# A change to a kernel

A Trainium2 kernel in raw Bass. Each change is traced through the code before it is run; then its result is given, and at the end why.

## The inputs

From the reference program:

~~~python
kernel_name = 'mk_adj_ffn_d4_adj_r2_d029d0'
~~~

The reference program's inputs, by name, type and shape:

~~~text
x: float32 [32, 256, 128]
adj: float32 [256, 256]
L0_gnn_W1: float32 [128, 128]
L0_gnn_b1: float32 [128]
L0_gnn_W2: float32 [128, 128]
L0_gnn_b2: float32 [128]
L0_ffn_gate_w: float32 [128, 8]
L0_ffn_gate_b: float32 [8]
L0_ffn_W1: float32 [8, 128, 256]
L0_ffn_b1: float32 [8, 256]
L0_ffn_W2: float32 [8, 256, 128]
L0_ffn_b2: float32 [8, 128]
L1_gnn_W1: float32 [256, 128]
L1_gnn_b1: float32 [256]
L1_gnn_g1: float32 [256]
L1_gnn_be1: float32 [256]
L1_gnn_W2: float32 [128, 256]
L1_gnn_b2: float32 [128]
L1_gnn_g2: float32 [128]
L1_gnn_be2: float32 [128]
L1_ffn_W_gat: float32 [128, 16]
L1_ffn_att_src: float32 [4, 4]
L1_ffn_att_dst: float32 [4, 4]
L1_ffn_b_gat: float32 [16]
L1_ffn_ln_gamma: float32 [16]
L1_ffn_ln_beta: float32 [16]
L1_ffn_W1: float32 [4, 128, 256]
L1_ffn_b1: float32 [4, 256]
L1_ffn_W2: float32 [4, 256, 128]
L1_ffn_b2: float32 [4, 128]
L1_ffn_edge_index: int32 [2, 524288]
L2_gnn_Wg0: float32 [128, 128]
L2_gnn_bg0: float32 [128]
L2_gnn_Wg1: float32 [128, 128]
L2_gnn_bg1: float32 [128]
L2_gnn_Wih: float32 [4, 512, 128]
L2_gnn_Whh: float32 [4, 512, 128]
L2_gnn_bih: float32 [4, 512]
L2_gnn_bhh: float32 [4, 512]
L2_ffn_router_w1: float32 [128, 64]
L2_ffn_router_b1: float32 [64]
L2_ffn_router_w2: float32 [64, 6]
L2_ffn_router_b2: float32 [6]
L2_ffn_expert_w1: float32 [6, 128, 128]
L2_ffn_expert_b1: float32 [6, 128]
L2_ffn_expert_w2: float32 [6, 128, 128]
L2_ffn_expert_b2: float32 [6, 128]
L2_ffn_expert_w3: float32 [6, 128, 128]
L2_ffn_expert_b3: float32 [6, 128]
L3_gnn_W_lin: float32 [128, 128]
L3_gnn_W_val: float32 [128, 128]
L3_gnn_a: float32 [4, 32]
L3_gnn_W_out: float32 [128, 128]
L3_gnn_src: int32 [256]
L3_gnn_dst: int32 [256]
L3_ffn_Wg: float32 [128, 8]
L3_ffn_bg: float32 [8]
L3_ffn_bias: float32 [8]
L3_ffn_W1: float32 [8, 128, 256]
L3_ffn_b1: float32 [8, 256]
L3_ffn_W2: float32 [8, 256, 128]
L3_ffn_b2: float32 [8, 128]
~~~

## The kernel

This version passes the check below. Parts that the changes do not touch are left out, as marked.

~~~python
from contextlib import ExitStack
import numpy as np
import concourse.bass as bass
from concourse import mybir
P = 128
B, N, D = 32, 256, 128
HALF = N // P
TOK = B * N
T = TOK // P
GRP = 4
NG = T // GRP
COLS = GRP * P
# ... lines 13 to 26 left out
    def free(self, ins):
        self.n += 1
        ins.then_inc(self.sem, 1)
# ... lines 30 to 48 left out
def setup_constants(nc, g, s):
# ... lines 50 to 57 left out
    with Scope(nc, "const") as c:
        (zeroed, made) = c.sems("zeroed", "made")
        with nc.Block() as block:
            @block.gpsimd
            def _(pool):
                nc.gpsimd.memset(g.ident[:, :], 0.0).then_inc(zeroed, 1)
                nc.gpsimd.memset(g.ones[:, :], 1.0).then_inc(zeroed, 1)
                nc.gpsimd.memset(g.eps5[:, :], 1e-5).then_inc(zeroed, 1)
                nc.gpsimd.memset(g.zero1[:, :], 0.0).then_inc(zeroed, 1)
                pool.wait_ge(zeroed, 4)
# ... lines 68 to 97 left out
def layer_norm(nc, g, tag, xn, xnT, loads=()):
    on_dve = (0, 1) if xnT is None else (0, 1, 2)
    on_act = tuple(k for k in range(GRP) if k not in on_dve)
    with Scope(nc, tag) as s:
# ... lines 102 to 108 left out
        stats_done, aggr_done, std_done, dve_step, norm_ready, dve_xn, act_xn, transposed, copied, loaded = s.sems(
            "stats_done", "aggr_done", "std_done", "dve_step", "norm_ready", "dve_xn", "act_xn", "transposed", "copied", "loaded")
        def target(t):
            return ring[:, (t // GRP) % 2, t % GRP, :] if xn is None else xn[:, t, :]
        with nc.Block() as block:
# ... lines 114 to 139 left out
            def _(act):
# ... lines 141 to 143 left out
                for i in range(NG + 1):
                    if i < NG:
                        if xn is None and i >= 2:
                            act.wait_ge(transposed, i - 1)
                        for k in on_act:
                            t = i * GRP + k
                            nc.scalar.activation(target(t), g.x[:, t, :], ACT.Identity, bias=nmr[:, t:t + 1],
                                                 scale=rstd[:, t:t + 1]).then_inc(act_xn, 1)
                    if xnT is not None and i >= 1:
                        act.wait_ge(transposed, i)
                        nc.scalar.activation(xnT[:, bass.ts(i - 1, COLS)], tp[:, (i - 1) % 2, :], ACT.Copy).then_inc(copied, 1)
# ... lines 155 to 178 left out
def gates(nc, g, tag, xnT, E, kind, b2, router=None, score_bias=None, router2=None, scores=None):
    with Scope(nc, tag) as s:
# ... lines 181 to 202 left out
        with nc.Block() as block:
# ... lines 204 to 244 left out
            def _(act):
# ... lines 246 to 260 left out
                for i in range(NG):
# ... lines 262 to 264 left out
                    nc.scalar.activation(gT[0:E, i % 2, :], pr[0:E, i % 2, :], ACT.Copy).then_inc(gt_copied, 1)
# ... lines 266 to 306 left out
        py = s.ps("py", [P, 2, GRP, P])
# ... lines 308 to 385 left out
        py = s.ps("py", [P, 2, GRP, P])
# ... lines 387 to 444 left out
def transpose_blocks(nc, g, tag, jobs):
    with Scope(nc, tag) as s:
        tp = s.ps("tp", [P, 2, COLS])
        turned, copied = s.sems("turned", "copied")
        with nc.Block() as block:
# ... lines 450 to 457 left out
            def _(act):
                for n, (dst, src) in enumerate(jobs):
                    act.wait_ge(turned, n + 1)
                    q, p = dst.shape
                    nc.scalar.activation(dst, tp[0:q, n % 2, 0:p], ACT.Copy).then_inc(copied, 1)
# ... lines 463 to 568 left out
def batch_norm(nc, g, tag, chunks, gamma, beta, func):
    M = len(chunks)
    with Scope(nc, tag) as s:
# ... lines 572 to 576 left out
        stats_done, aggr_done, std_done, dve_step, affine_ready, applied = s.sems(
            "stats_done", "aggr_done", "std_done", "dve_step", "affine_ready", "applied")
        with nc.Block() as block:
# ... lines 580 to 594 left out
            def _(act):
# ... lines 596 to 598 left out
                for m in range(M):
                    for i in range(NG // 4):
                        y = chunks[m][:, bass.ts(i, 4 * COLS)]
                        nc.scalar.activation(y, y, func, bias=sh[:, m:m + 1], scale=sc[:, m:m + 1]).then_inc(applied, 1)
# ... lines 603 to 616 left out
def normal_adjacency(nc, g, tag, AhT):
    with Scope(nc, tag) as s:
# ... lines 619 to 624 left out
        dve_step, deg_done, root_done, diag_done, row_done = s.sems("dve_step", "deg_done", "root_done", "diag_done", "row_done")
        with nc.Block() as block:
            @block.vector
            def _(dve):
# ... lines 629 to 637 left out
                dve.wait_ge(root_done, 1)
# ... lines 639 to 647 left out
            def _(act):
                act.wait_ge(deg_done, 1)
                nc.scalar.activation(dinv[:, :], dinv[:, :], ACT.Sqrt).then_inc(root_done, 1)
# ... lines 651 to 665 left out
        gates_mm, gates_act, cell_done, tanh_done, state_done, dve_step = s.sems(
            "gates_mm", "gates_act", "cell_done", "tanh_done", "state_done", "dve_step")
# ... lines 668 to 786 left out
def leaky(nc, link, out, z, slope=0.2):
    link(nc.vector.scalar_tensor_tensor(out, z, slope, z, ALU.mult, ALU.max))
def gat_scores(nc, g, tag, xnT, W_gat, att_src, att_dst, b_gat, ln_g, ln_b, edges, scores):
# ... lines 790 to 797 left out
    with Scope(nc, tag) as s:
# ... lines 799 to 1083 left out
        with Scope(nc, tag + "f") as f:
# ... lines 1085 to 1091 left out
            with nc.Block() as block:
# ... lines 1093 to 1097 left out
                def _(act):
                    act.wait_ge(root_in, 1)
                    nc.scalar.activation(v[:, :], v[:, :], ACT.Sqrt, bias=g.eps5[:, :], scale=1.0 / HE).then_inc(root_out, 1)
# ... lines 1101 to 1137 left out
def edge_attention(nc, g, tag, W_lin, W_val, a, W_out, src, dst):
# ... lines 1139 to 1141 left out
    with Scope(nc, tag) as s:
# ... lines 1143 to 1151 left out
        both = s.sb("both", [P, HALF, E])
# ... lines 1153 to 1156 left out
        with Scope(nc, tag + "i") as k:
# ... lines 1158 to 1166 left out
            loaded, zeroed, dve_step, hot_done, gathered, log_in, log_out, amat_loaded, place_done, sorted_done = k.sems(
                "loaded", "zeroed", "dve_step", "hot_done", "gathered", "log_in", "log_out", "amat_loaded", "place_done", "sorted_done")
            with nc.Block() as block:
                @block.sync
                def _(sp):
# ... lines 1172 to 1176 left out
                    sp.wait_ge(zeroed, 1)
# ... lines 1178 to 1181 left out
                def _(dve):
                    link = Chain(dve, dve_step)
                    nc.vector.memset(amat[:, :], 0.0).then_inc(zeroed, 1)
# ... lines 1185 to 1242 left out
        aggregate_T(nc, g, tag + "a0", xn, both, zT, ACT.Copy)
        linear_T(nc, g, tag + "l0", [zT[:, :]], [WT[:, 0, :]], [qT[:, :]], ACT.Identity, g.zero1[:, :])
        aggregate_T(nc, g, tag + "a1", xn, hot_n[:, 1, :, :], zT, ACT.Copy)
# ... lines 1246 to 1249 left out
        with Scope(nc, tag + "m") as k:
# ... lines 1251 to 1261 left out
            (dve_step, leaky_done, dots_done, sc_done, turned, exp_in, exp_out, ex_turned, ex_copied, sum_done,
             loop_step) = k.sems("dve_step", "leaky_done", "dots_done", "sc_done", "turned", "exp_in", "exp_out",
                                 "ex_turned", "ex_copied", "sum_done", "loop_step")
            with nc.Block() as block:
                @block.vector
                def _(dve):
# ... lines 1268 to 1271 left out
                    dve.wait_ge(dots_done, 1)
# ... lines 1273 to 1300 left out
                def _(pe):
# ... lines 1302 to 1305 left out
                    last.then_inc(dots_done, 1)
# ... lines 1307 to 1320 left out
        aggregate_T(nc, g, tag + "a2", vals, hot_e[:, 0, :, :], zT, ACT.Copy)
# ... lines 1322 to 1326 left out
LARGE = 2.0 ** 50
def laplacian(nc, g, tag, Bm):
    with Scope(nc, tag) as s:
        tmp = s.sb("tmp", [P, HALF, N])
        deg = s.sb("deg", [P, HALF])
        dinv = s.sb("dinv", [P, HALF])
        pos = s.sb("pos", [P, HALF])
        half = s.sb("half", [P, HALF])
        drow = s.ps("drow", [P, N])
        dve_step, deg_done, root_done, diag_done, row_done = s.sems("dve_step", "deg_done", "root_done", "diag_done", "row_done")
        with nc.Block() as block:
            @block.vector
            def _(dve):
                link = Chain(dve, dve_step)
                degrees(nc, g, link, deg, g.adj, g.adjT, tmp)
                link(nc.vector.tensor_scalar(pos[:, :], deg[:, :], 0.0, None, ALU.is_gt))
                link(nc.vector.tensor_scalar(dinv[:, :], deg[:, :], 1e-30, None, ALU.max))
                link(nc.vector.reciprocal(dinv[:, :], dinv[:, :]))
                dve.sem_inc(deg_done, 1)
                dve.wait_ge(root_done, 1)
                link(nc.vector.tensor_tensor(half[:, :], dinv[:, :], dinv[:, :], ALU.mult))
                link(nc.vector.tensor_tensor(half[:, :], half[:, :], deg[:, :], ALU.mult))
                link(nc.vector.tensor_scalar(half[:, :], half[:, :], -0.5, 1.5, ALU.mult, ALU.add))
                link(nc.vector.tensor_tensor(dinv[:, :], dinv[:, :], half[:, :], ALU.mult))
                link(nc.vector.tensor_tensor(dinv[:, :], dinv[:, :], pos[:, :], ALU.mult))
                for h in range(HALF):
                    nc.vector.tensor_scalar(tmp[:, h, 0:P], g.ident[:, :], dinv[:, h:h + 1], None,
                                            ALU.mult).then_inc(diag_done, 1)
                link(nc.vector.tensor_tensor(Bm[:, :, :], g.adj[:, :, :], g.adjT[:, :, :], ALU.add))
                link(nc.vector.tensor_scalar(Bm[:, :, :], Bm[:, :, :], -0.5, None, ALU.mult))
                for h in range(HALF):
                    d = Bm[:, h, bass.ts(h, P)]
                    link(nc.vector.scalar_tensor_tensor(d, g.ident[:, :], deg[:, h:h + 1], d, ALU.mult, ALU.add))
                    link(nc.vector.tensor_scalar(Bm[:, h, :], Bm[:, h, :], dinv[:, h:h + 1], None, ALU.mult))
                dve.wait_ge(row_done, 1)
                link(nc.vector.tensor_tensor(Bm[:, :, :], Bm[:, :, :],
                                             drow[:, :].unsqueeze(1).to_broadcast([P, HALF, N]), ALU.mult))
                for h in range(HALF):
                    d = Bm[:, h, bass.ts(h, P)]
                    link(nc.vector.tensor_tensor(d, d, g.ident[:, :], ALU.subtract))
            @block.scalar
            def _(act):
                act.wait_ge(deg_done, 1)
                nc.scalar.activation(dinv[:, :], dinv[:, :], ACT.Sqrt).then_inc(root_done, 1)
            @block.tensor
            def _(pe):
                pe.wait_ge(diag_done, HALF)
                for h in range(HALF):
                    last = nc.tensor.matmul(drow[:, bass.ts(h, P)], g.ones[:, :], tmp[:, h, 0:P], start=True, stop=True)
                last.then_inc(row_done, 1)
def tridiagonalise(nc, g, tag, Bm, As, VV, dL, eL):
    STRIP = 32
    LAST = N - 2
    starts = list(range(0, LAST, STRIP))
    with Scope(nc, tag) as s:
        below = s.sb("below", [P, HALF, N])
        eye = s.sb("eye", [P, HALF, N])
        Z = s.sb("Z", [P, 2, HALF, 2 + 2 * STRIP])
        Zs = s.sb("Zs", [P, HALF, 2 * STRIP])
        ZT = s.sb("ZT", [2 * STRIP, 2, N])
        ya = s.sb("ya", [P, HALF, N, 2])
        junk = s.sb("junk", [P, 2, HALF, 2 * STRIP])
        corr = s.sb("corr", [P, HALF])
        y = s.sb("y", [P, HALF])
        yn = s.sb("yn", [P, HALF])
        base = s.sb("base", [P, HALF])
        vnm = s.sb("vnm", [P, HALF])
        NB = s.sb("NB", [P, N])
        V1 = s.sb("V1", [P, N])
        KV = s.sb("KV", [P, N])
        KK = s.sb("KK", [P, N])
        VA = s.sb("VA", [P, N])
        pick = s.sb("pick", [P, HALF, N])
        names = ["sgn", "al2", "root", "t1", "t2", "t3", "nk", "nkh", "kb", "c1", "g1", "g"]
        row = s.sb("row", [P, len(names)])
        w = {n: row[:, k:k + 1] for k, n in enumerate(names)}
        dots = s.ps("dots", [P, 512])
        own = s.ps("own", [P, 512])
        prod = s.ps("prod", [P, 512])
        late = s.ps("late", [P, 512])
# ... lines 1407 to 1415 stand in the diff
            return (0, 1) if i + 1 < P else (1,)
        def strip_of(i):
            return i // STRIP
        with nc.Block() as block:
            @block.gpsimd
            def _(pool):
                for m in (below, eye):
                    nc.gpsimd.memset(m[:, :, :], 1.0).then_inc(zeroed, 1)
                pool.wait_ge(zeroed, 2)
                for m, op in ((below, ALU.is_gt), (eye, ALU.is_equal)):
                    nc.gpsimd.affine_select(out=m[:, :, :], in_=m[:, :, :], compare_op=op, fill=0.0, base=0,
                                            pattern=[[P, HALF], [-1, N]], channel_multiplier=1).then_inc(masks, 1)
            @block.tensor
            def _(pe):
                pe.wait_ge(init, 1)
                for i in range(LAST):
                    b, J, hs = strip_of(i) % 2, i % STRIP, halves(i)
                    r, h1 = i + 1, (i + 1) // P
                    pe.wait_ge(x_set, i + 1)
                    pe.wait_ge(w_set, i)
                    if J == 0 and i > 0:
                        pe.wait_ge(applied, strip_of(i))
                    for h in hs:
                        last = nc.tensor.matmul(dots[:, 0:1 + 2 * J], Z[:, b, h, 0:1].to_broadcast([P, P]), Z[:, b, h, 0:1 + 2 * J],
                                                start=(h == hs[0]), stop=(h == 1))
                    last.then_inc(dots_done, 1)
                    nc.tensor.matmul(own[:, 0:1 + 2 * J], eye[:, h1, r:r + 1].to_broadcast([P, P]), Z[:, b, h1, 0:1 + 2 * J],
                                     start=True, stop=True).then_inc(own_done, 1)
                    for m in hs:
                        for h in hs:
                            last = nc.tensor.matmul(prod[:, m:m + 1], As[:, h, bass.ts(m, P)], Z[:, b, h, 0:1],
                                                    start=(h == hs[0]), stop=(h == 1))
                    last.then_inc(prod_done, 1)
                    pe.wait_ge(late_in, i + 1)
                    if i > 0:
                        pe.wait_ge(va_kept, i)
                    for h in hs:
                        last = nc.tensor.matmul(late[:, 0:2], Z[:, b, h, 1 + 2 * J:2 + 2 * J].to_broadcast([P, P]), ya[:, h, r, :],
                                                start=(h == hs[0]), stop=(h == 1))
                    last.then_inc(late_done, 1)
                    if J == STRIP - 1 and i + 1 < LAST:
                        k = strip_of(i)
                        nh = halves(i + 1)
                        pe.wait_ge(swapped, k + 1)
                        if k > 0:
                            pe.wait_ge(turned_kept, k)
                        for h in nh:
                            nc.tensor.transpose(turned[:, 0, bass.ts(h, P)], Z[:, b, h, 1:1 + 2 * STRIP], g.ident[:, :])
                            last = nc.tensor.transpose(turned[:, 1, bass.ts(h, P)], Zs[:, h, :], g.ident[:, :])
                        last.then_inc(turned_done, 1)
                        pe.wait_ge(turned_kept, k + 1)
                        c0 = nh[0] * P
                        for m in nh:
                            last = nc.tensor.matmul(rank[:, m, c0:], ZT[:, 1, bass.ts(m, P)], ZT[:, 0, c0:], start=True, stop=True)
                        last.then_inc(rank_done, 1)
                J, b = LAST % STRIP, strip_of(LAST) % 2
                pe.wait_ge(x_set, LAST + 1)
                pe.wait_ge(w_set, LAST)
                nc.tensor.matmul(own[:, 0:1 + 2 * J], eye[:, 1, N - 1:N].to_broadcast([P, P]), Z[:, b, 1, 0:1 + 2 * J],
                                 start=True, stop=True).then_inc(own_done, 1)
                pe.wait_ge(picked, 1)
                for h in range(HALF):
                    last = nc.tensor.matmul(diag_row[:, :], g.ones[:, :], pick[:, h, :], start=(h == 0), stop=(h == 1))
                last.then_inc(diag_done, 1)
            @block.scalar
            def _(act):
# ... lines 1482 to 1488 stand in the diff
                        top = min(i + 1, P - 1) - k * STRIP
                        if top > 0:
                            nc.scalar.activation(VV[:, 0, k * STRIP:k * STRIP + top], Z[:, k % 2, 0, 1:2 * top:2], ACT.Copy)
                        nc.scalar.activation(VV[:, 1, k * STRIP:i + 1], Z[:, k % 2, 1, 1:2 + 2 * J:2], ACT.Copy).then_inc(kept, 1)
                    if J == STRIP - 1 and i + 1 < LAST:
                        c0 = halves(i + 1)[0] * P
                        act.wait_ge(turned_done, k + 1)
                        nc.scalar.activation(ZT[:, :, c0:], turned[:, :, c0:], ACT.Copy).then_inc(turned_kept, 1)
            @block.vector
            def _(dve):
                tt, ts, stt = nc.vector.tensor_tensor, nc.vector.tensor_scalar, nc.vector.scalar_tensor_tensor
                link = Chain(dve, dve_step)
                dve.wait_ge(masks, 2)
                link.free(nc.vector.memset(VV[:, :, :], 0.0))
                link.free(nc.vector.memset(ya[:, :, :, :], 0.0))
                link.free(nc.vector.memset(NB[:, :], 0.0))
                link.free(nc.vector.memset(pick[:, :, :], 0.0))
                link.free(nc.vector.tensor_copy(As[:, :, :], Bm[:, :, :]))
                link(tt(Z[:, 0, :, 0], Bm[:, :, 0], below[:, :, 0], ALU.mult))
                dve.sem_inc(x_set, 1)
                dve.sem_inc(init, 1)
                def column(h, r, b, J):
                    pairs = Z[:, b, h, 1:1 + 2 * J].rearrange("p (j t) -> p j t", t=2)
                    by_row = own[:, 1:1 + 2 * J].rearrange("p (j t) -> p j t", t=2)[:, :, ::-1]
                    return nc.vector.tensor_tensor_reduce(
                        out=junk[:, 0, h, 0:2 * J].rearrange("p (j t) -> p j t", t=2), in0=pairs, in1=by_row, scale=1.0,
                        scalar=As[:, h, r:r + 1], op0=ALU.mult, op1=ALU.add, accum_out=ya[:, h, r, 1:2])
                for i in range(LAST):
                    k, J, hs = strip_of(i), i % STRIP, halves(i)
                    b, nb_next = k % 2, strip_of(i + 1) % 2
                    h0, r = hs[0], i + 1
                    x, v, wv = (Z[:, b, h0:, n] for n in (0, 1 + 2 * J, 2 + 2 * J))
                    at = slice(i, i + 1)
                    dve.wait_ge(root_done, i + 1)
                    if J > 0:
                        for h in hs:
                            pairs = Z[:, b, h, 1:1 + 2 * J].rearrange("p (j t) -> p j t", t=2)
                            by_dot = dots[:, 1:1 + 2 * J].rearrange("p (j t) -> p j t", t=2)[:, :, ::-1]
                            link.free(nc.vector.tensor_tensor_reduce(
                                out=junk[:, 1, h, 0:2 * J].rearrange("p (j t) -> p j t", t=2), in0=pairs, in1=by_dot, scale=1.0,
                                scalar=0.0, op0=ALU.mult, op1=ALU.add, accum_out=corr[:, h:h + 1]))
                    corr_at = link.n
                    dve.wait_ge(own_done, i + 1)
                    link.free(ts(w["sgn"], own[:, 0:1], 0.0, 2.0, ALU.is_ge, ALU.mult))
                    sgn_at = link.n
                    link.free(ts(w["al2"], own[:, 0:1], 2.0, None, ALU.mult))
                    if J > 0:
                        for h in hs:
                            link.free(column(h, r, b, J))
                    else:
                        link.free(nc.vector.tensor_copy(ya[:, h0:, r, 1], As[:, h0:, r]))
                    column_at = link.n
                    dve.wait_ge(dve_step, sgn_at)
                    link(stt(NB[:, at], w["sgn"], -1.0, w["root"], ALU.add, ALU.mult))
                    link.free(stt(v, eye[:, h0:, r], NB[:, at], x, ALU.mult, ALU.add))
                    v_at = link.n
                    link.free(tt(w["t1"], w["al2"], NB[:, at], ALU.add))
                    link.free(tt(V1[:, at], own[:, 0:1], NB[:, at], ALU.add))
                    dve.wait_ge(prod_done, i + 1)
                    if J > 0:
                        dve.wait_ge(dve_step, corr_at)
                        link.free(tt(ya[:, h0:, r, 0], prod[:, h0:HALF], corr[:, h0:], ALU.add))
                    else:
                        link.free(nc.vector.tensor_copy(ya[:, h0:, r, 0], prod[:, h0:HALF]))
                    dve.wait_ge(dve_step, link.n)
                    dve.sem_inc(late_in, 1)
                    link(stt(w["t2"], w["t1"], NB[:, at], dots[:, 0:1], ALU.mult, ALU.add))
                    link.free(stt(y[:, h0:], ya[:, h0:, r, 1], NB[:, at], ya[:, h0:, r, 0], ALU.mult, ALU.add))
# ... lines 1557 to 1568 stand in the diff
                    link.free(ts(w["kb"], KV[:, at], NB[:, at], 1.0, ALU.mult, ALU.add))
                    dve.wait_ge(dve_step, base_at)
                    link.free(tt(base[:, h0:], base[:, h0:], below[:, h0:, r], ALU.mult))
                    dve.wait_ge(dve_step, link.n)
                    dve.wait_ge(late_done, i + 1)
                    link.free(tt(w["g1"], late[:, 1:2], w["kb"], ALU.mult))
                    g1_at = link.n
                    link.free(tt(w["c1"], late[:, 1:2], NB[:, at], ALU.mult))
                    c1_at = link.n
                    dve.wait_ge(dve_step, g1_at)
# ... lines 1579 to 1584 stand in the diff
                    if J == STRIP - 1 and k > 0:
                        dve.wait_ge(kept, k)
                        dve.wait_ge(turned_done, k)
                    stt(Z[:, nb_next, h0:, 0], vnm[:, h0:], w["g"], base[:, h0:], ALU.mult, ALU.add).then_inc(x_set, 1)
                    dve.wait_ge(dve_step, kk_at)
                    stt(wv, v, KK[:, at], yn[:, h0:], ALU.mult, ALU.add).then_inc(w_set, 1)
                    if J == STRIP - 1 and i + 1 < LAST:
                        nh = halves(i + 1)
                        dve.wait_ge(w_set, i + 1)
                        if k > 0:
                            dve.wait_ge(turned_done, k)
                        link(nc.vector.tensor_copy(Zs[:, nh[0]:, :].rearrange("p h (j t) -> p h j t", t=2),
                                                   Z[:, b, nh[0]:, 1:1 + 2 * STRIP].rearrange("p h (j t) -> p h j t", t=2)[:, :, :, ::-1]))
                        dve.sem_inc(swapped, 1)
                        dve.wait_ge(rank_done, k + 1)
                        c0 = nh[0] * P
                        for m in nh:
                            link.free(tt(As[:, m, c0:], As[:, m, c0:], rank[:, m, c0:], ALU.add))
                        dve.wait_ge(dve_step, link.n)
                        dve.sem_inc(applied, 1)
                J, b = LAST % STRIP, strip_of(LAST) % 2
                dve.wait_ge(own_done, LAST + 1)
                link.free(column(1, N - 1, b, J))
                link.free(ts(NB[:, LAST:LAST + 1], own[:, 0:1], -1.0, None, ALU.mult))
                dve.wait_ge(va_kept, LAST)
                dve.wait_ge(dve_step, link.n)
                link.free(tt(pick[:, :, 1:N], ya[:, :, 1:N, 1], eye[:, :, 1:N], ALU.mult))
                link(tt(pick[:, :, 0:1], Bm[:, :, 0:1], eye[:, :, 0:1], ALU.mult))
                dve.sem_inc(picked, 1)
                span = slice(0, LAST)
                link.free(tt(KV[:, span], KV[:, span], VA[:, span], ALU.mult))
                link(tt(V1[:, span], V1[:, span], V1[:, span], ALU.mult))
                link(tt(KK[:, span], KK[:, span], V1[:, span], ALU.mult))
                link(tt(KV[:, span], KV[:, span], KK[:, span], ALU.add))
                dve.wait_ge(diag_done, 1)
                link.free(nc.vector.tensor_copy(dL[:, 0, :], diag_row[:, :]))
                link(ts(eL[:, 0, :], NB[:, :], -1.0, None, ALU.mult))
                link(stt(dL[:, 0, 1:N - 1], KV[:, span], 2.0, dL[:, 0, 1:N - 1], ALU.mult, ALU.add))
def apply_reflections(nc, g, tag, VV, X):
    SQUARINGS = 7
    with Scope(nc, tag) as s:
        VT = s.sb("VT", [P, HALF, N])
        L = s.sb("L", [P, HALF, P])
        LT = s.sb("LT", [P, HALF, P])
        R = s.sb("R", [P, HALF, P])
        low = s.sb("low", [P, P])
        G = s.sb("G", [P, HALF, P])
        tmp = s.sb("tmp", [P, HALF, P])
        tau = s.sb("tau", [P, HALF])
        ntau = s.sb("ntau", [P, HALF])
        W = s.sb("W", [P, N])
        pa = s.ps("pa", [P, 512])
        pb = s.ps("pb", [P, 512])
        pc = s.ps("pc", [P, 512])
        transpose_blocks(nc, g, tag + "t", [(VT[:, b, bass.ts(a, P)], VV[:, a, bass.ts(b, P)]) for a in range(HALF) for b in range(HALF)])
        mm_done, dve_step, low_done, ready = s.sems("mm_done", "dve_step", "low_done", "ready")
        with nc.Block() as block:
            @block.gpsimd
            def _(pool):
                nc.gpsimd.affine_select(out=low[:, :], in_=g.ones[:, :], compare_op=ALU.is_gt, fill=0.0, base=0,
                                        pattern=[[-1, P]], channel_multiplier=1).then_inc(low_done, 1)
            @block.tensor
            def _(pe):
                for b in range(HALF):
                    for h in range(HALF):
                        last = nc.tensor.matmul(pa[:, bass.ts(b, P)], VV[:, h, bass.ts(b, P)], VV[:, h, bass.ts(b, P)],
                                                start=(h == 0), stop=(h == 1))
                last.then_inc(mm_done, 1)
                pe.wait_ge(ready, 1)
                for b in range(HALF):
                    last = nc.tensor.transpose(pb[:, bass.ts(b, P)], L[:, b, :], g.ident[:, :])
                last.then_inc(mm_done, 1)
                for k in range(SQUARINGS - 1):
                    pe.wait_ge(ready, 2 + k)
                    for b in range(HALF):
                        nc.tensor.matmul(pa[:, bass.ts(b, P)], LT[:, b, :], L[:, b, :], start=True, stop=True)
                        nc.tensor.matmul(pb[:, bass.ts(b, P)], L[:, b, :], LT[:, b, :], start=True, stop=True)
                        last = nc.tensor.matmul(pc[:, bass.ts(b, P)], LT[:, b, :], R[:, b, :], start=True, stop=True)
                    last.then_inc(mm_done, 1)
                pe.wait_ge(ready, SQUARINGS + 1)
# ... lines 1665 to 1728 left out
        (dve_step,) = s.sems("dve_step")
# ... lines 1730 to 1744 left out
def eigenvalues(nc, g, tag, dL, eL, lam):
# ... lines 1746 to 1756 left out
    with Scope(nc, tag) as s:
# ... lines 1758 to 1794 left out
         under_set, total_done) = s.sems("dve_step", "kk_done", "coeffs_set", "shifts_set", "scaled", "rows", "a_rows", "signed",
# ... lines 1796 to 1799 left out
        with nc.Block() as block:
# ... lines 1801 to 1809 left out
            def _(act):
# ... lines 1811 to 1815 left out
                for turn in range(PASSES):
# ... lines 1817 to 1819 left out
                    nc.scalar.activation(sg[:, 0:2, :], m[:, (turn * nruns) % 2, 1, :].unsqueeze(1).to_broadcast([P, 2, W]), ACT.Sign,
                                         scale=2.0 ** 60, bias=tiny[:, :]).then_inc(signed, 1)
                    coefficients(turn, 1, 0, RUNS[1])
                    for n, (c, a, b) in enumerate(groups):
                        act.wait_ge(rows, turn * (M - 1) + top[n] - 1)
                        nc.scalar.activation(sg[:, first[c] + a + 1:first[c] + b + 1, :],
                                             m[:, (turn * nruns + c) % 2, a + 2:b + 2, :], ACT.Sign,
                                             scale=2.0 ** 60, bias=tiny[:, :]).then_inc(signed, 1)
# ... lines 1828 to 1964 left out
def eigenvectors(nc, g, tag, dL, eL, lam, V):
# ... lines 1966 to 1970 left out
    with Scope(nc, tag) as s:
# ... lines 1972 to 2012 left out
         norm_out) = s.sems("dve_step", "pivot_step", "squares", "ne2_set", "nl_set", "filled", "top_in", "top_out", "rte_in",
                            "rte_out", "root_in", "root_out", "norm_in", "norm_out")
        with nc.Block() as block:
# ... lines 2016 to 2032 left out
            def _(act):
# ... lines 2034 to 2039 left out
                for L in range(L5):
                    for c in range(HALF):
                        for a, d in enumerate((dL[:, L, :], dL[:, L, ::-1])):
                            nc.scalar.activation(q[:, :, a, L, c], d, ACT.Identity, scale=LARGE, bias=nl[:, c:c + 1]).then_inc(filled, 1)
# ... lines 2044 to 2247 left out
        mm_done, copied, dve_step = s.sems("mm_done", "copied", "dve_step")
# ... lines 2249 to 2333 left out
def spectral_layer(nc, g, w):
    with Scope(nc, "l0g") as s:
# ... lines 2336 to 2345 left out
        aggregate_T(nc, g, "l0g_in", xn, U, aT, ACT.Copy)
# ... lines 2347 to 2359 left out
def batch_norm_layer(nc, g, w):
    n = "L1_gnn_"
    with Scope(nc, "l1g") as s:
# ... lines 2363 to 2374 left out
        aggregate_T(nc, g, "l1g_agg", xn, AhT, aggT, ACT.Copy)
        y = s.sb("y", [P, 2, TOK])
        halves = [y[:, 0, :], y[:, 1, :]]
        linear_T(nc, g, "l1g_1", [aggT[:, :]], [W1T[:, :]], halves, ACT.Identity, v["b1"][:, :])
        batch_norm(nc, g, "l1g_n1", halves, v["g1"][:, :], v["be1"][:, :], ACT.Relu)
        linear_T(nc, g, "l1g_2", halves, [W2T[:, 0, :], W2T[:, 1, :]], [aggT[:, :]], ACT.Identity, v["b2"][:, :])
# ... lines 2381 to 2483 left out
~~~

## The check

Each version is built for the chip and then run in the instruction-level simulator with its race detector on. The run must end, and the outputs must be finite and agree with the reference within bounds. A version can fail by a data race, a semaphore race, a deadlock, NaN or inf, wrong values, a read of memory that it has not written, or a refusal by the build. The simulator fills memory that was never written with NaN and refuses most reads of bytes that still belong to an earlier tile.

## Change 1, to the kernel above

~~~diff
--- before.py
+++ after.py
@@ -1407,9 +1407,9 @@
         turned = s.ps("turned", [2 * STRIP, 2, N])
         rank = s.ps("rank", [P, HALF, N])
         diag_row = s.ps("diag_row", [P, N])
-        (masks, zeroed, init, dve_step, x_set, w_set, dots_done, own_done, prod_done, root_done, va_set, late_in, late_done, va_kept,
+        (nk_set, act_step, masks, zeroed, init, dve_step, x_set, w_set, dots_done, own_done, prod_done, root_done, va_set, late_in, late_done, va_kept,
          swapped, turned_done, turned_kept, rank_done, applied, kept, picked, diag_done) = s.sems(
-            "masks", "zeroed", "init", "dve_step", "x_set", "w_set", "dots_done", "own_done", "prod_done", "root_done", "va_set",
+            "nk_set", "act_step", "masks", "zeroed", "init", "dve_step", "x_set", "w_set", "dots_done", "own_done", "prod_done", "root_done", "va_set",
             "late_in", "late_done", "va_kept", "swapped", "turned_done", "turned_kept", "rank_done", "applied", "kept", "picked",
             "diag_done")
         def halves(i):
@@ -1482,7 +1482,11 @@
                 for i in range(LAST):
                     act.wait_ge(dots_done, i + 1)
                     nc.scalar.activation(w["root"], dots[:, 0:1], ACT.Sqrt).then_inc(root_done, 1)
-                    act.wait_ge(w_set, i + 1)
+                    h0 = halves(i)[0]
+                    act.wait_ge(nk_set, i + 1)
+                    nc.scalar.activation(yn[:, h0:], y[:, h0:], ACT.Copy, scale=w["nk"]).then_inc(act_step, 1)
+                    nc.scalar.activation(w["nkh"], w["nk"], ACT.Square, scale=0.5 ** 0.5).then_inc(act_step, 1)
+                    act.wait_ge(late_done, i + 1)
                     nc.scalar.activation(VA[:, i:i + 1], late[:, 1:2], ACT.Copy).then_inc(va_kept, 1)
                     J, k = i % STRIP, strip_of(i)
                     if J == STRIP - 1 or i == LAST - 1:
@@ -1557,12 +1561,13 @@
                     y_at = link.n
                     link.free(ts(w["t3"], w["t2"], 1e-30, -0.5, ALU.max, ALU.mult))
                     dve.wait_ge(dve_step, link.n)
+                    if i > 0:
+                        dve.wait_ge(act_step, 2 * i)
                     link(nc.vector.reciprocal(w["nk"], w["t3"]))
+                    dve.sem_inc(nk_set, 1)
                     link.free(tt(KV[:, at], w["nk"], V1[:, at], ALU.mult))
                     kv_at = link.n
                     link.free(stt(vnm[:, h0:], v, w["nk"], below[:, h0:, r], ALU.mult, ALU.mult))
-                    link.free(stt(w["nkh"], w["nk"], 0.5, w["nk"], ALU.mult, ALU.mult))
-                    link.free(ts(yn[:, h0:], y[:, h0:], w["nk"], None, ALU.mult))
                     dve.wait_ge(dve_step, kv_at)
                     link.free(stt(base[:, h0:], y[:, h0:], KV[:, at], ya[:, h0:, r, 1], ALU.mult, ALU.add))
                     base_at = link.n
@@ -1579,6 +1584,7 @@
                     link.free(stt(w["g"], late[:, 0:1], KV[:, at], w["g1"], ALU.mult, ALU.add))
                     g_at = link.n
                     dve.wait_ge(dve_step, c1_at)
+                    dve.wait_ge(act_step, 2 * (i + 1))
                     link.free(ts(KK[:, at], late[:, 0:1], w["c1"], w["nkh"], ALU.add, ALU.mult))
                     kk_at = link.n
                     dve.wait_ge(dve_step, g_at)
~~~

### Trace

1. Hunks in order.
   - Semaphores `nk_set` and `act_step` are added to the `s.sems` unpacking and to the name list, both in first position.
   - ACT loop: `act.wait_ge(w_set, i + 1)` goes. A wait on `nk_set`, an ACT write of `yn[:, h0:]` from `y` and `nk`, an ACT write of `nkh`, and a wait on `late_done` before the `VA` copy come in.
   - DVE: a wait `act_step >= 2 * i` is put before the `nk` reciprocal, then `sem_inc(nk_set, 1)`. The DVE writes of `nkh` and `yn` go.
   - DVE: a wait `act_step >= 2 * (i + 1)` is put before `KK`.
   - PSUM touched by moved reads: `late`, read by ACT. No tensor is added.

2. Names. Both lists gain the two names at the front in the same order, so no binding shifts. `act_step` rises by 2 per trip and only from ACT; `nk_set` rises by 1 and only from DVE. ACT is strict FIFO by the Trainium skill's PSUM page, and the waits ask for the full count of a trip, so neither partial value passes. At i=0, `nk_set` reaches 1 and `act_step` 2; at i=100, 101 and 202; at i=253, 254 and 508.

3. Are the inputs of the new `yn` written first? `y` is written by `link.free(stt(y[:, h0:], ...))`, then `t3`, then `dve.wait_ge(dve_step, link.n)` covers both. `nk` is written by `link(nc.vector.reciprocal(w["nk"], w["t3"]))`, and `link`, unlike `link.free`, is followed directly by dependent work such as `dve.sem_inc(deg_done, 1)` in `laplacian`, so it includes the wait. `nk_set` rises only then. `h0 = halves(i)[0]` equals DVE's `hs[0]`: 0 for i up to 126, 1 from 127. The read is fed.

4. Consumers of `yn` and `nkh`. `KK` reads `nkh` after `act_step >= 2 * (i + 1)`, and `stt(wv, v, KK[:, at], yn[:, h0:], ...)` is later on DVE behind the same wait. The values agree: Square of nk·sqrt(0.5) is 0.5·nk², and Copy with scale `nk` is y·nk. Scale as a [P,1] operand is a documented operand of ACTIVATE; whether the builder accepts it for Copy in particular is not printed, while Identity takes one in `layer_norm`.

5. Overwrites in the next trip.
   - `y` in trip i+1 is rewritten after DVE passed `act_step >= 2 * (i + 1)` in trip i, so ACT's read is done.
   - `nk` is rewritten behind `act_step >= 2 * i`, the same count one trip later.
   - `nkh` in trip i+1 is rewritten by ACT after `nk_set` i+2, which follows the `dve_step` waits covering `KK` of trip i.
   - `yn` is read last by `wv`, which raises `w_set`, not `dve_step`. PE's `pe.wait_ge(w_set, i)` precedes the dots of the next trip, and ACT waits `dots_done` before it reaches the next `yn`. That chain orders it.

6. The removed `w_set` wait also stood before the `VV` copies. Do they read unfinished columns? They read `Z[..., 1:2 + 2 * J:2]`, columns 1, 3, ..., 1+2J, which are the v columns; w sits at 2+2J. At J=31 the last read column is 63 and `wv` writes column 64. At i=253, J=29, the last read is 59 and `wv` writes 60; the new x goes to column 0. v of trip i was complete before `late_in`, which precedes `late_done`. Earlier w columns were complete through `w_set` i, PE and `dots_done`. The buffer's later reuse is guarded by `dve.wait_ge(kept, k)`. This removal is harmless for `Z`.

7. Does a cycle arise? DVE in trip i waits for ACT's two ops, which need `dots_done` i+1 and `nk_set` i+1, both already given. ACT then waits `late_done`, which PE gives after `late_in` and `va_kept` i. At a strip end, ACT waits `turned_done` k+1, which needs `swapped`; DVE raises that after `wv`, past its `act_step` wait. No cycle.

8. The removed wait also separated two engines on `late`. Before, ACT read `late[:, 1:2]` after `w_set` i+1, which follows `wv`, which follows `KK`, the last DVE read of `late`. Now `act.wait_ge(late_done, i + 1)` and `dve.wait_ge(late_done, i + 1)` release on the same event. ACT then reads `late[:, 1:2]` into `VA`; DVE reads `late[:, 1:2]` for `g1` and `c1`, and `late[:, 0:1]` for `g` and `KK`.

9. Does any line order those? DVE's `act_step` wait covers ACT's work only through the two ops issued ahead of the `VA` copy. `va_kept` is waited on by PE and, after the loop, by DVE at LAST; not inside DVE's trip. So nothing orders the `VA` read against `g1`, `c1`, `g` or `KK`. `late` is [P, 512] float-sized, one whole bank, on all 128 partitions, so both readers hit the same bank and quadrants.

10. Is a read against a read harmful? The Trainium skill's PSUM page says that ScalarE and VectorE touching one bank and quadrant at once raise `PSUM_COLLISION`, reads against reads included, with wrong data for the readers. The printed code keeps such pairs apart: on `dots`, DVE waits `root_done` i+1, ACT's read, before its own first `dots` read, even for `corr`, which does not use the root. Timing: ACT's two small ops run while DVE does `KV`, `vnm`, `base` and `kb`, so ACT can already stand at `late_done` when it rises. The overlap is reachable from trip 0.

11. Write side of `late`: PE's next write waits `va_kept` i and `late_in`, which follows DVE's completed reads. That side closes. The values themselves are unchanged.

12. Weighing: data flow, counts and liveness close. The one open place is the unordered ACT and DVE access to bank `late` after `late_done`, met in the first trips. The forecast is a PSUM bank conflict; the doubt is whether the detector counts two reads as one. If it does not, the change should pass.

Verdict before the run: it fails with a data race (chance of passing: 42 in 100).

### Result

The version failed with a data race.

~~~text
PsumBankConflict: PSUM bank conflict (core 0): DVE READ(l0g_tri_late) and the earlier Activation READ(l0g_tri_late) both use PSUM bank 3, partitions 0-31, and nothing orders them: the earlier instruction is Activation instruction #9 and engine DVE is only synchronized with Activation instructions through #6.
Prior Instruction I-2970 : ACT Activation wait:S[l0g_tri_late_done]>=1 out=[dt.float32@l0g_tri_VA_set:[[256, 128], [1, 1]]] in=[dt.float32@l0g_tri_late_set+1:[[512, 128], [1, 1]], 0, 1, 0] func=ActivationFunctionType.Copy  update:S[l0g_tri_va_kept]++1
Current Instruction I-4812 : DVE TensorTensor wait:S[l0g_tri_late_done]>=1 out=[dt.float32@l0g_tri_row_set+10:[[12, 128], [1, 1]]] in=[dt.float32@l0g_tri_late_set+1:[[512, 128], [1, 1]], dt.float32@l0g_tri_row_set+8:[[12, 128], [1, 1]]] op=AluOpType.mult  update:S[l0g_tri_dve_step]++1
~~~

## Trying a fix

Step 9 found this fault. DVE I-4812 is `g1` and Activation I-2970 the `VA` copy; both wait only `l0g_tri_late_done`>=1 and read PSUM bank 3. The copy needs its `w_set` wait back, because `w_set` follows every DVE read of `late`.

~~~diff
--- before.py
+++ after.py
@@ -1487,5 +1487,5 @@
                     nc.scalar.activation(yn[:, h0:], y[:, h0:], ACT.Copy, scale=w["nk"]).then_inc(act_step, 1)
                     nc.scalar.activation(w["nkh"], w["nk"], ACT.Square, scale=0.5 ** 0.5).then_inc(act_step, 1)
-                    act.wait_ge(late_done, i + 1)
+                    act.wait_ge(w_set, i + 1)
                     nc.scalar.activation(VA[:, i:i + 1], late[:, 1:2], ACT.Copy).then_inc(va_kept, 1)
                     J, k = i % STRIP, strip_of(i)
~~~

`w_set` i+1 comes from `wv`, behind `KK`, so all DVE reads of `late` precede the `VA` copy, and PE rewrites `late` only after `va_kept`. `wv` needs `act_step` 2(i+1), which ACT raises before this wait, so no cycle forms. `yn` and `nkh` stay on ACT, and their next writes now also follow `w_set`. What remains open is the values: ScalarE's Copy with `nk` as scale and its Square must hold the bounds. Chance of passing: 90 in 100.

The patched version passed the check.

The pass confirms that ordering the `VA` copy after `w_set` removes the conflict, and that the ACT forms of `yn` and `nkh` hold the bounds; the patched version was not run on a chip. It is a cure that gives up letting the `VA` and `VV` copies start before `wv`. A DVE wait for `va_kept` i + 1 before `g1` would keep the `late_done` wait, but was not run.

## Why change 1 failed

The rule that decides the case is in the Trainium skill's PSUM page: two engines on one bank and quadrant must be ordered, reads against reads included. That page measured ScalarE and VectorE reads colliding, with error 1004 and mostly wrong reader data, so a chip is at risk whenever they overlap. Before the change, `act.wait_ge(w_set, i + 1)` kept the `VA` copy behind DVE's last read of `late`.

The trace in hindsight. Steps 8 to 10 decided it, and they hold. The first result settles step 12's doubt "whether the detector counts two reads as one": it reports the pair as a conflict. It also shows that the build accepts Copy with a [P,1] scale, left open in step 4, since the program ran and the patched version keeps it. Step 3's reading of `link` rested on left-out lines of `Chain`, inferred from use. Step 6 found the removal harmless for `Z`; with `w_set` restored, that wait stands there again, and the relaxed form's `Z` ordering beyond the first conflict was not run.

To carry over. When a wait before a PSUM access is removed or moved to an earlier event, list every other engine's access to that bank and quadrant, reads included, and check that a wait on one side or the other still orders each of them against it.
